# A change to a kernel

A Trainium2 kernel in raw Bass. Each change is traced through the code before it is run; then its result is given, and at the end why.

## The inputs

From the reference program:

~~~python
kernel_name = 'mk_flamingo_gated_d4_seqx_r4_63bc36'
~~~

The reference program's inputs, by name, type and shape:

~~~text
x: float32 [4, 1024, 256]
ctx_1024: float32 [4, 77, 256]
mask_BxSxS2_ik1: int32 [4, 1024, 77]
g_xattn: float32 [4]
g_ffn: float32 [4]
L0_xattn_Wq: float32 [256, 256]
L0_xattn_bq: float32 [256]
L0_xattn_Wk: float32 [256, 256]
L0_xattn_bk: float32 [256]
L0_xattn_Wv: float32 [256, 256]
L0_xattn_bv: float32 [256]
L0_xattn_Wo: float32 [256, 256]
L0_xattn_bo: float32 [256]
L0_ffn_prototypes: float32 [32, 256]
L0_ffn_B: float32 [32, 16, 256]
L0_ffn_A: float32 [32, 256, 16]
L0_ffn_bias: float32 [32, 256]
L0_ffn_temp: float32 []
L1_xattn_w_kv: float32 [256, 2048]
L1_xattn_w_q: float32 [256, 1024]
L1_xattn_w_out1: float32 [1024, 256]
L1_xattn_w_out2: float32 [256, 256]
L1_xattn_gamma: float32 [256]
L1_ffn_w_gate: float32 [1024, 256]
L1_ffn_w_up: float32 [1024, 256]
L1_ffn_w_down: float32 [256, 1024]
L2_xattn_Wk1: float32 [16, 256, 16]
L2_xattn_Wv1: float32 [16, 256, 16]
L2_xattn_Wq1: float32 [16, 256, 16]
L2_xattn_Wo1: float32 [256, 256]
L2_xattn_bo1: float32 [256]
L2_xattn_Wk2: float32 [16, 256, 16]
L2_xattn_Wv2: float32 [16, 256, 16]
L2_xattn_Wq2: float32 [16, 256, 16]
L2_xattn_Wo2: float32 [256, 256]
L2_xattn_bo2: float32 [256]
L2_xattn_Wf: float32 [256, 256]
L2_xattn_bf: float32 [256]
L2_xattn_g1: float32 [256]
L2_xattn_b1: float32 [256]
L2_xattn_g2: float32 [256]
L2_xattn_b2: float32 [256]
L2_xattn_g3: float32 [256]
L2_xattn_b3: float32 [256]
L2_ffn_router_indices: int32 [512, 2]
L2_ffn_routing_weights: float32 [512, 8]
L2_ffn_gate_up_proj: float32 [8, 256, 512]
L2_ffn_gate_up_proj_bias: float32 [8, 512]
L2_ffn_down_proj: float32 [8, 256, 256]
L2_ffn_down_proj_bias: float32 [8, 256]
L3_xattn_Wq: float32 [256, 256]
L3_xattn_bq: float32 [256]
L3_xattn_Wk: float32 [256, 256]
L3_xattn_bk: float32 [256]
L3_xattn_Wv: float32 [256, 256]
L3_xattn_bv: float32 [256]
L3_ffn_gate_kernel: float32 [256, 8]
L3_ffn_w0_kernel: float32 [8, 256, 512]
L3_ffn_w1_kernel: float32 [8, 256, 512]
L3_ffn_wo_kernel: float32 [8, 512, 256]
~~~

## The kernel

This version passes the check below. Parts that the changes do not touch are left out, as marked.

~~~python
from contextlib import ExitStack
import concourse.bass as bass
from concourse import mybir
import numpy as np
P = 128
D = 256
KD = D // P
B, S = 4, 1024
T = B * S // P
TB = S // P
CH = 4
CT = CH * P
# ... lines 13 to 40 left out
ZONE_B = 34 * 256
# ... lines 42 to 50 left out
    def up(self, n=1):
        self.k += n
        return self.base + self.k
# ... lines 54 to 70 left out
    def settle(self, eng):
        eng.sem_inc(self.settled[str(eng.engine)], 1)
# ... lines 73 to 78 left out
def wide(ap, shape):
    return ap.to_broadcast(shape)
# ... lines 81 to 88 left out
        block = ctx.enter_context(nc.Block())
        @block.sync
        def _(sp):
            sp.dma_start(chip.x[:, 0:CH * D].rearrange("p (t d) -> p t d", d=D), dram["x"][:, 0:CH, :]).then_inc(chip.loaded, 16)
            sp.dma_start(chip.ctxT[:], dram["ctxT"]).then_inc(chip.loaded, 16)
            chip.load(sp, ["L0_Wk"], dram)
            sp.dma_start(chip.headmask[:], dram["headmask"]).then_inc(chip.loaded, 16)
            for n, name in enumerate(COL):
                sp.dma_start(chip.cols[:, 2 * n:2 * n + 2], dram[name]).then_inc(chip.loaded, 16)
            chip.load(sp, ["L0_Wv", "L0_Wq"], dram)
            sp.dma_start(chip.x[:, CH * D:TB * D].rearrange("p (t d) -> p t d", d=D), dram["x"][:, CH:TB, :]).then_inc(chip.loaded, 16)
            sp.dma_start(raw_gates[:, 0:B], dram["g_xattn"].partition_broadcast(P)).then_inc(gates_in, 16)
            sp.dma_start(raw_gates[:, B:], dram["g_ffn"].partition_broadcast(P)).then_inc(gates_in, 16)
            sp.dma_start(chip.vec("L0_xattn_bo"), dram["L0_xattn_bo"].partition_broadcast(P)).then_inc(chip.loaded, 16)
            chip.load(sp, ["L0_Wo"], dram)
        @block.gpsimd
        def _(pool):
            nc.gpsimd.memset(chip.ident[:], 0.0).then_inc(zeroed, 1)
            nc.gpsimd.memset(chip.neghalf[:], -0.5)
            nc.gpsimd.memset(chip.half[:], 0.5)
            nc.gpsimd.memset(chip.ones[:], 1.0)
            pool.wait_ge(zeroed, 1)
            nc.gpsimd.affine_select(out=chip.ident[:], in_=chip.ident[:], compare_op=ALU.not_equal, fill=1.0,
                                    base=0, pattern=[[-1, P]], channel_multiplier=1)
            nc.gpsimd.iota(chip.iota[:], [[1, 32]], base=0, channel_multiplier=0,
                           allow_small_or_imprecise_dtypes=True)
        @block.scalar
        def _(act):
            act.wait_ge(gates_in, 32)
            nc.scalar.activation(chip.gates[:], raw_gates[:], ACT.Tanh)
def fold_stage(chip, dram):
    nc, w = chip.nc, chip.w
    scale, gate = 0.125, chip.gates[:, 1:2]
# ... lines 122 to 127 left out
        def sb(name, shape, dt=F32):
            return ctx.enter_context(nc.sbuf_tensor(f"L1_{name}", shape, dt))
# ... lines 130 to 134 left out
        xn, xT = sb("xn", [P, CH, D]), sb("xT", [P, 2, KD, CT])
# ... lines 136 to 138 left out
        stat, mv, ve = sb("stat", [P, 2, CH, 6]), sb("mv", [P, 2, CH, 2]), sb("ve", [P, 2, CH])
        rs, nm, nb = sb("rs", [P, 2, CH]), sb("nm", [P, 2, CH]), sb("nb", [P, 2, CH])
# ... lines 141 to 153 left out
        stats_done, rstd_done, xn_done = sem("stats_done"), sem("rstd_done"), sem("xn_done")
# ... lines 155 to 157 left out
        stats2_done, rstd2_done, norm2_done, x_done = sem("stats2_done"), sem("rstd2_done"), sem("norm2_done"), sem("x_done")
        dve_step, pool_step = sem("dve_step"), sem("pool_step")
        abs_done, sums_done, tern_done = sem("abs_done"), sem("sums_done"), sem("tern_done")
        block = ctx.enter_context(nc.Block())
        def batch_of(g):
            return B - 1 - g // 2
        def tile(g, i):
            t = batch_of(g) * TB + g % 2 * CH + i
            return chip.x[:, t * D:(t + 1) * D]
# ... lines 167 to 193 left out
        def _(sp):
            sp.wait_ge(s_full, 6 * UN)
            chip.settle(sp)
            chip.load(sp, WEIGHTS["L1F"], dram)
# ... lines 198 to 415 left out
            def link(ins):
                ins.then_inc(dve_step, 1)
                dve.wait_ge(dve_step, step.up())
# ... lines 419 to 490 left out
            def link(ins):
                ins.then_inc(pool_step, 1)
                pool.wait_ge(pool_step, step.up())
# ... lines 494 to 534 left out
    scale, gate = 0.25, chip.gates[:, 0:1]
# ... lines 536 to 538 left out
        def sb(name, shape, dt=F32):
            return ctx.enter_context(nc.sbuf_tensor(f"L0_{name}", shape, dt))
# ... lines 541 to 545 left out
        xn, xT = sb("xn", [P, CH, D]), sb("xT", [P, KD, CT])
# ... lines 547 to 553 left out
        stat, mv, rs, ve = sb("stat", [P, 2, CH, 6]), sb("mv", [P, 2, CH, 2]), sb("rs", [P, 2, CH]), sb("ve", [P, 2, CH])
# ... lines 555 to 560 left out
        stats_done, rstd_done, xn_done = sem("stats_done"), sem("rstd_done"), sem("xn_done")
# ... lines 562 to 564 left out
        x_done = sem("x_done")
        dve_step, pool_step = sem("dve_step"), sem("pool_step")
        block = ctx.enter_context(nc.Block())
# ... lines 568 to 585 left out
        def _(sp):
            def mask(b):
                if b:
                    sp.wait_ge(masks_done, b)
                sp.dma_start(mask_i[:], dram["mask"][:, b * TB:(b + 1) * TB, :]).then_inc(mask_in, 16)
            mask(0)
            for b in range(1, B):
                sp.dma_start(chip.x[:, b * TB * D:(b + 1) * TB * D].rearrange("p (t d) -> p t d", d=D),
                             dram["x"][:, b * TB:(b + 1) * TB, :]).then_inc(chip.followed, 16)
            chip.load(sp, WEIGHTS["L0F"], dram)
            for name in VEC[1:]:
                sp.dma_start(chip.vec(name), dram[name].partition_broadcast(P)).then_inc(chip.followed, 16)
            for b in range(1, B):
                mask(b)
# ... lines 600 to 788 left out
            def link(ins):
                ins.then_inc(dve_step, 1)
                dve.wait_ge(dve_step, step.up())
# ... lines 792 to 851 left out
            def link(ins):
                ins.then_inc(pool_step, 1)
                pool.wait_ge(pool_step, step.up())
# ... lines 855 to 902 left out
    scale = float(np.float32(1.0 / np.sqrt(np.float32(NC))))
# ... lines 904 to 908 left out
        def sb(name, shape, dt=F32):
            return ctx.enter_context(nc.sbuf_tensor(f"L2_{name}", shape, dt))
# ... lines 911 to 915 left out
        xn, xT = sb("xn", [P, CH, D]), sb("xT", [P, KD, CT])
# ... lines 917 to 922 left out
        stat, mv, ve = sb("stat", [P, 2, 2, CH, 6]), sb("mv", [P, 2, 2, CH, 2]), sb("ve", [P, 2, 2, CH])
        rs, nm, nb = (sb(n, [P, 2, 2, CH]) for n in ("rs", "nm", "nb"))
# ... lines 925 to 942 left out
        xn_done, ring_full, ring_free = sem("xn_done"), sem("ring_full"), sem("ring_free")
# ... lines 944 to 946 left out
        stats_done, rstd_done, n_done, c_done = sem("stats_done"), sem("rstd_done"), sem("n_done"), sem("c_done")
        z_done, stats2_done, rstd2_done, y_done, x_done = sem("z_done"), sem("stats2_done"), sem("rstd2_done"), sem("y_done"), sem("x_done")
# ... lines 949 to 951 left out
        dve_step, pool_step = sem("dve_step"), sem("pool_step")
        block = ctx.enter_context(nc.Block())
# ... lines 954 to 957 left out
        def tile(g, i):
            return chip.x[:, (CH * g + i) * D:(CH * g + i + 1) * D]
# ... lines 960 to 1219 left out
            def link(ins):
                ins.then_inc(dve_step, 1)
                dve.wait_ge(dve_step, step.up())
# ... lines 1223 to 1345 left out
            def link(ins):
                ins.then_inc(pool_step, 1)
                pool.wait_ge(pool_step, step.up())
# ... lines 1349 to 1467 left out
        done = sum(m * clamp(t + (phase - i) + (1 if self.order.index(i) < self.order.index(phase) else 0)) for i, m in enumerate(self.per) if m)
# ... lines 1469 to 1483 left out
        def sb(name, shape, dt=F32):
            return ctx.enter_context(nc.sbuf_tensor(f"L0F_{name}", shape, dt))
# ... lines 1486 to 1492 left out
        stat, mv, ve, rs = sb("stat", [P, 2, 6]), sb("mv", [P, 2, 2]), sb("ve", [P, 2]), sb("rs", [P, 2])
        xn, xT = sb("xn", [P, 2, D]), sb("xT", [P, 2, KD, P])
# ... lines 1495 to 1505 left out
        block = ctx.enter_context(nc.Block())
        @block.sync
        def _(sp):
            sp.dma_start(tinv[:], dram["L0F_temp"].partition_broadcast(P)).then_inc(s["temp_in"], 16)
            chip.load(sp, WEIGHTS["L1"], dram)
# ... lines 1511 to 1633 left out
            pool.sem_inc(s["x_done"], 2)
# ... lines 1635 to 1641 left out
                nc.gpsimd.tensor_tensor(rs[:, p:p + 1], ve[:, p:p + 1], chip.neghalf[:, 0:1], ALU.pow).then_inc(s["rstd_done"], 1)
# ... lines 1643 to 1663 left out
                nc.gpsimd.tensor_tensor(tile_of(chip, t), tile_of(chip, t), res[:, p, :], ALU.add).then_inc(s["x_done"], 1)
            none = lambda t, p: None
            pipelined(pool, [rstd, none, score, root, none, add], order=(3, 5, 2, 0))
def ternary_stage(chip, dram):
# ... lines 1668 to 1679 left out
    with ExitStack() as ctx:
        def sb(name, shape, dt=F32):
            return ctx.enter_context(nc.sbuf_tensor(f"L1F_{name}", shape, dt))
        def ps(name, shape, dt=F32):
            return ctx.enter_context(nc.psum_tensor(f"L1F_{name}", shape, dt))
        g_ps, u_ps = ps("gate_ps", [P, INNER]), ps("up_ps", [P, INNER])
# ... lines 1686 to 1697 stand in the diff
            return chip.x[:, t * D:(t + 1) * D]
        def cols(n):
            return slice(GROUPS[n].start, GROUPS[n].stop)
# ... lines 1701 to 1706 left out
        def _(sp):
            chip.load(sp, WEIGHTS["L2S"], dram)
        @block.tensor
        def _(pe):
            def turn_x(t):
# ... lines 1712 to 1773 left out
        def _(dve):
            step = Count(s["dve_step"])
            def ahead(stats, norms):
                for t in stats:
                    nc.vector.bn_stats(stat[:, t, :], tile(t)).then_inc(s["dve_step"], 1)
                    measured = step.up()
# ... lines 1780 to 1783 left out
                for t in norms:
                    dve.wait_ge(s["rstd_done"], group_of[t] + 1)
                    if t >= 8:
                        dve.wait_ge(s["xq_done"], t - 7)
                    nc.vector.tensor_scalar(xn[:, t % 8, :], tile(t), mv[:, t, 0:1], rs[:, t:t + 1], ALU.subtract, ALU.mult).then_inc(s["dve_step"], 1)
                    normed = step.up()
                if norms:
# ... lines 1791 to 1796 stand in the diff
                    dve.wait_ge(s["xT_full"], t - 1)
                nc.vector.tensor_scalar(xq[:, t % 2, :], xn[:, t % 8, :], ix[:, t:t + 1], ROUND, ALU.mult, ALU.add).then_inc(s["xq_done"], 1)
            def multiply(t):
                dve.wait_ge(s["silu_done"], t + 1)
                dve.wait_ge(s["u_full"], t + 1)
                nc.vector.tensor_tensor(h[:, t % 2, :], h[:, t % 2, :], u_ps[:], ALU.mult).then_inc(s["h_done"], 1)
                dve.wait_ge(s["h_done"], t + 1)
                nc.vector.tensor_reduce(ah[:, t:t + 1], h[:, t % 2, :], AX.X, ALU.max, apply_absolute_value=True).then_inc(s["ah_done"], 1)
# ... lines 1805 to 1808 left out
            for at in range(1, LAST):
# ... lines 1810 to 1815 stand in the diff
        def _(pool):
            step = Count(s["pool_step"])
            def link(ins):
                ins.then_inc(s["pool_step"], 1)
                pool.wait_ge(s["pool_step"], step.up())
            def rstd(n):
# ... lines 1822 to 1824 left out
                nc.gpsimd.tensor_tensor(rs[:, c], ve[:, c], chip.neghalf[:, c], ALU.pow).then_inc(s["rstd_done"], 1)
# ... lines 1826 to 1838 left out
                nc.gpsimd.tensor_tensor(s2[:, t:t + 1], ai[:, t:t + 1], us127[:, t:t + 1], ALU.mult).then_inc(s["s2_done"], 1)
            def add(t):
                pool.wait_ge(s["o_free"], t + 1)
                nc.gpsimd.tensor_tensor(tile(t), tile(t), res[:, t % 2, :], ALU.add).then_inc(s["x_done"], 1)
# ... lines 1843 to 1849 left out
            for at in range(1, LAST):
                if 0 <= at - 4 < T:
                    scale_h(at - 4)
                for n in SCALE_AT.get(at, ()):
# ... lines 1854 to 1859 stand in the diff
    nc, w = chip.nc, chip.w
    G, E = T // CH, 8
    KS = CH * NC
    gate, gate_f = chip.gates[:, 3:4], chip.gates[:, B + 2:B + 3]
    l_ps, consts = a["l_ps"], a["consts"]
    FC = 2
# ... lines 1866 to 1872 left out
    with ExitStack() as ctx:
        def sb(name, shape, dt=F32):
            return ctx.enter_context(nc.sbuf_tensor(f"L3_{name}", shape, dt))
        def ps(name):
            return ctx.enter_context(nc.psum_tensor(f"L3_{name}", [P, 512], F32))
        def sem(name):
            return ctx.enter_context(nc.semaphore(f"L3_{name}"))
        T_ps, D_ps = [ps(f"turn_ps{i}") for i in range(2)], [ps(f"o_ps{i}") for i in range(4)]
        s_ps = ps("s_ps")
# ... lines 1882 to 1891 left out
        stat, mv, ve = sb("stat", [P, 2, 2, CH, 6]), sb("mv", [P, 2, 2, CH, 2]), sb("ve", [P, 2, CH])
        rs, nm, nb = sb("rs", [P, 2, 2, CH]), sb("nm", [P, 2, CH]), sb("nb", [P, 2, CH])
        wgu, wdn = a["w1"], a["wo"][:, 0:KD, :]
        work = a["wo"][:, KD:2 * KD, :].rearrange("p k n -> p (k n)")
        gated, sig, up, hT = (work[:, n * FC * CT:(n + 1) * FC * CT].rearrange("p (c t) -> p c t", c=FC) for n in range(4))
# ... lines 1897 to 1904 left out
        stat0, mv0, ve0, rs0 = sb("stat0", [P, CH, 6]), sb("mv0", [P, CH, 2]), sb("ve0", [P, CH]), sb("rs0", [P, CH])
# ... lines 1906 to 1909 left out
        p_copied, x_done, l_full = sem("p_copied"), sem("x_done"), sem("l_full")
# ... lines 1911 to 1914 left out
        sig_done, h_done, routed_done = sem("sig_done"), sem("h_done"), sem("routed_done")
        dve_step, x_out, xn_out = sem("dve_step"), sem("x_out"), [sem(f"xn_out{i}") for i in range(2)]
        block = ctx.enter_context(nc.Block())
        def tile(g, n):
            t = GROUP[g] * CH + n
            return chip.x[:, t * D:(t + 1) * D]
# ... lines 1921 to 2229 left out
            def link(ins):
                ins.then_inc(dve_step, 1)
                dve.wait_ge(dve_step, step.up())
# ... lines 2233 to 2432 left out
def self_stage(chip, dram):
# ... lines 2434 to 2437 left out
    KR = 6 * HD
    MR = KR + 2
# ... lines 2440 to 2464 left out
    with ExitStack() as ctx:
        def sb(name, shape, dt=F32):
            return ctx.enter_context(nc.sbuf_tensor(f"L2S_{name}", shape, dt))
        def ps(name, shape, dt=F32):
            return ctx.enter_context(nc.psum_tensor(f"L2S_{name}", shape, dt))
        s_ps = [ps(f"s_ps{i}", [P, S]) for i in range(2)]
# ... lines 2471 to 2473 left out
        stat, mv, ve, rs = sb("stat", [P, TB, 6]), sb("mv", [P, TB, 2]), sb("ve", [P, TB]), sb("rs", [P, TB])
        stat_y, mv_y, ve_y, rs_y = sb("stat_y", [P, TB, 6]), sb("mv_y", [P, TB, 2]), sb("ve_y", [P, TB]), sb("rs_y", [P, TB])
        xn = sb("xn", [P, TB, D])
        xT = sb("xT", [P, KD, S])
        rest = sb("rest", [P, 512])
        part = sb("part", [P, 2, 3, S], BF16)
        q6 = sb("q6", [MR, 2, 2, 4, 512], BF16)
        k6 = sb("k6", [MR, 2, 4, S], BF16)
# ... lines 2482 to 2486 left out
        xres = behind[:, 2 * S:].rearrange("p (t d) -> p t d", d=D)
# ... lines 2488 to 2495 left out
        ready = sb("ready", [P, 1])
# ... lines 2497 to 2504 left out
        block = ctx.enter_context(nc.Block())
        def nothing(*a):
            pass
        def self_walk(first, more, begin=nothing, unit=nothing, peak=nothing, turn_max=nothing, values=nothing, copy_out=nothing, turn_out=nothing,
# ... lines 2509 to 2512 left out
            for q in range(QUADS):
                peaks = list(range(NP)) if q + 1 < QUADS or more else []
                for st in range(NS):
# ... lines 2516 to 2568 left out
                    done = (q, st - 2) if st > 1 else (q - 1, NS - 2 + st)
                    if done[0] >= 0 or not first:
                        values(*done)
                        if done[1] in (TB // 2 - 1, NS - 1):
                            copy_out(done[0], STEPS[done[1]][0])
        def last_walk(values=nothing, copy_out=nothing, turn_out=nothing, spread=nothing):
            spread()
            values(QUADS - 1, NS - 2)
# ... lines 2577 to 2584 stand in the diff
                turn_x(c)
            for c in range(2):
                for f in range(2):
                    project(0, c, f)
# ... lines 2589 to 2599 left out
        def uses_of_r(first, more):
            uses = []
            self_walk(first, more, turn_max=lambda q, half: uses.append(("m", q, half)), turn_out=lambda q, c: uses.append(("o", q, c)),
                      turn_x=lambda n: uses.append(("x", n)), project=lambda n, half: uses.append(("p", n)) if half else None,
# ... lines 2604 to 2740 left out
        def _(pe):
# ... lines 2742 to 2758 left out
            def loaded(b, q, n):
# ... lines 2760 to 2763 left out
            def max_turned(q, half):
                nc.tensor.transpose(r_ps[0:16, 0:P], mx[:, q % 2, half].rearrange("p h i -> p (h i)"), chip.ident[:]).then_inc(s["r_full"], 1)
            def prologue():
                def turn_x(c):
# ... lines 2768 to 2774 stand in the diff
                        pe.wait_ge(s["act_pre"], 2 * c + 2)
# ... lines 2776 to 2782 left out
                def first_v(t):
# ... lines 2784 to 2790 left out
                def peak(q, n):
# ... lines 2792 to 2796 left out
                def turn_max(q, half):
# ... lines 2798 to 2804 left out
            def batch(b, first, more):
                r = Uses(b, first, more)
                def peak(q, n):
# ... lines 2808 to 2928 left out
        def _(act):
# ... lines 2930 to 2932 left out
            def copy(dst, src, done):
                nc.scalar.activation(dst, src, ACT.Copy).then_inc(s[done], 1)
            def rows_of_v(t, n):
                return v[:, t:t + n, 0:H * VC].rearrange("p t (h c) -> p t h c", c=VC)[:, :, :, 0:HD]
            def copied_out(b, q, c, read):
                act.wait_ge(s["pv_done"], NS * QUADS * b + NS * q + (TB // 2 if c == 0 else NS) + NS + 1)
                if read is not None:
# ... lines 2940 to 2947 stand in the diff
                        copy(xT[:, f, c * 512:(c + 1) * 512], s_ps[f][:, c * 512:(c + 1) * 512], "act_pre")
                def project(m, c, f):
# ... lines 2950 to 2954 left out
                def first_v(t):
# ... lines 2956 to 2962 left out
            def batch(b, first, more):
# ... lines 2964 to 2978 left out
                def turn_x(n):
# ... lines 2980 to 3008 left out
        def _(dve):
# ... lines 3010 to 3012 left out
            dve.sem_inc(s["y_done"], 4)
# ... lines 3014 to 3029 left out
            def out_scaled(b, q, c, full):
                dve.wait_ge(s["r_full"], full)
                o = r_ps[:].rearrange("p (i h d) -> p i h d", i=4, h=4)
                nc.vector.reciprocal(rc[:], o[:, :, :, HD]).then_inc(s["rc_done"], 1)
                dve.wait_ge(s["rc_done"], 2 * QUADS * b + 2 * q + c + 1)
                at = 4 * (q % QUADS) * HD
                dst = att[:, 4 * c:4 * c + 4, at:at + 4 * HD].rearrange("p i (h d) -> p i h d", h=4)
# ... lines 3037 to 3055 stand in the diff
                    cols, mid, split, number = slice(c * 512, (c + 1) * 512), ("mid_low", "mid_done")[c], ("split_low", "split_done")[c], 2 * m + f + 1
                    dve.wait_ge(s["act_pre"], (5, 11)[m] + (2, 3)[m] * c + f)
                    nc.vector.tensor_tensor(first_rest[:, f, cols], projected(m, c, f), part[:, f, 0, cols], ALU.subtract).then_inc(s["rest_done"], 1)
                    dve.wait_ge(s["rest_done"], n)
                    nc.vector.tensor_copy(part[:, f, 1, cols], first_rest[:, f, cols]).then_inc(s[mid], 1)
                    dve.wait_ge(s[mid], number)
                    nc.vector.tensor_tensor(part[:, f, 2, cols], first_rest[:, f, cols], part[:, f, 1, cols], ALU.subtract).then_inc(s[split], 1)
                def peak(q, n):
# ... lines 3064 to 3070 stand in the diff
                def peak(q, n):
                    largest(q, n, NP * QUADS * b + NP * q + n)
                def turn_max(q, half):
                    if q or not first:
# ... lines 3075 to 3078 left out
                def norm_stats(n):
                    for i in range(4 * n, 4 * n + 4):
                        ins = nc.vector.bn_stats(stat[:, i, :], chip.x[:, bass.ds((TB * nb + i) * D, D)])
                    ins.then_inc(s["stat_done"], 1)
                def rstd():
# ... lines 3084 to 3088 left out
                def norm(n):
# ... lines 3090 to 3094 left out
                def project(n, k):
# ... lines 3096 to 3155 left out
            def epilogue():
                r = Uses(B - 1, False, False)
                def spread():
                    for i in range(4):
                        ins = nc.vector.bn_aggr(chip.tail[:, i, :], stat_y[:, i, :])
                def turn_out(q, c):
                    out_scaled(B - 1, q, c, r.full(("o", q, c)))
                last_walk(spread=spread, turn_out=turn_out)
# ... lines 3164 to 3169 stand in the diff
            nc.gpsimd.affine_select(out=cmask[:], in_=cmask[:], compare_op=ALU.is_ge, fill=BIG, base=0,
                                    pattern=[[-1, P]], channel_multiplier=1).then_inc(s["const_done"], 1)
            pool.wait_ge(s["const_done"], 1)
            pool.sem_inc(s["masked"], 4 * TB)
            pool.sem_inc(s["scaled"], 4)
            def power(out, var, spread, eps, ready, number, added, done, t=slice(0, TB)):
                pool.wait_ge(s[ready], number)
                chip.settle(pool)
                nc.gpsimd.tensor_scalar(var[:, t], spread[:, t, 1], eps, None, ALU.add).then_inc(s[added], 1)
                pool.wait_ge(s[added], number)
                nc.gpsimd.tensor_tensor(out[:, t], var[:, t], chip.neghalf[:, t], ALU.pow).then_inc(s[done], 1)
            def send_rows(q, half, full):
                pool.wait_ge(s["r_dve"], full)
                chip.settle(pool)
                for p in range(2):
                    nc.gpsimd.dma_start(q6[KR + p:KR + p + 1, q % 2, half].rearrange("o h (i t) -> o (h i) t", t=P),
# ... lines 3186 to 3192 stand in the diff
                def project(m, c, f):
                    if m or not f:
                        return
                    cols = slice(c * 512, (c + 1) * 512)
# ... lines 3197 to 3213 left out
                def turn_max(q, half):
                    send_rows(q, half, 2 + PAD_DVE)
                first_walk(rstd=rstd, project=project, turn_max=turn_max)
            def batch(b, first, more):
# ... lines 3218 to 3224 left out
                                                pattern=[[1, P]], channel_multiplier=-1).then_inc(s["masked"], 1)
# ... lines 3226 to 3234 stand in the diff
                    power(rs, ve, mv, 1e-5, "stats_done", b + 2, "ve_done", "rstd_done")
                def rstd_y():
                    power(rs_y, ve_y, mv_y, 1e-6, "stats_y_done", b, "ve_y_done", "rstd_y_done")
                def scale(g):
# ... lines 3239 to 3251 left out
def mixture_stage(chip, dram):
    nc = chip.nc
    E, F = 8, 512
    FK = F // P
    BLOCKS = T * P * 2 // P + E - 1
    NJ = BLOCKS + 1
    TE = T * E
    with ExitStack() as outer, ExitStack() as routing:
        def keep(name, shape, dt=F32):
            return outer.enter_context(nc.sbuf_tensor(f"L3F_{name}", shape, dt))
        w0 = chip.arena[:, 0:KD * E * F].rearrange("p (k n) -> p k n", k=KD)
        w1, wo = keep("w1", [P, KD, E * F]), keep("wo", [P, FK, E * D])
        wg, table, rows = keep("wg", [P, KD, E]), keep("table", [1, NJ], I32), keep("rows", [P, 3, NJ], I32)
        before, ranked, tri = keep("before", [P, P]), keep("before_b", [P, P], BF16), keep("tri_b", [P, 2, T + 1, E], BF16)
        ones_b, iota_r, jota, steps, rev = keep("ones_b", [P, P], BF16), keep("iota_r", [P, P]), keep("jota", [P, NJ]), keep("steps", [P, T]), keep("rev", [P, E])
        code, pad, zeros = keep("code", [P, 2 * T], I16), keep("pad", [P, 1]), keep("zeros", [P, D])
        trif = chip.arena[:, ARENA - 2 * (T + 1) * E:ARENA].rearrange("p (c t e) -> p c t e", c=2, t=T + 1)
        l_ps = routing.enter_context(nc.psum_tensor("L3F_l_ps", [P, 512], F32))
# ... lines 3270 to 3298 left out
def place_tokens(chip, dram, a):
    nc = chip.nc
    E, NJ, l_ps = a["E"], a["NJ"], a["l_ps"]
    TE, PAIRS, PART = T * E, 2 * T, 16
    with ExitStack() as ctx:
        def sb(name, shape, dt=F32):
            return ctx.enter_context(nc.sbuf_tensor(f"L3R_{name}", shape, dt))
        def ps(name):
            return ctx.enter_context(nc.psum_tensor(f"L3R_{name}", [P, 512], F32))
        n_ps, c_ps, v_ps, sT_ps = ps("n_ps"), ps("c_ps"), ps("v_ps"), ps("sT_ps")
        top, is_top, ranked, first, hot = sb("top", [P, 2, T]), sb("is_top", [P, T, E]), sb("ranked", [P, T, E]), sb("first", [P, 2, T]), sb("hot", [P, 2, T, E])
        rest, both, counts = sb("rest", [P, T, E]), sb("both", [P, TE], BF16), sb("counts", [P, 2, P], BF16)
        over, blocks, tri8, upto, start = sb("over", [P, E, T]), sb("blocks", [P, E]), sb("tri8", [P, E, E]), sb("upto", [P, E]), sb("start", [P, E])
        place, picked, slot = sb("place", [P, T, E]), sb("picked", [P, 2, T, E]), sb("slot", [P, PAIRS])
        sloti, spot, line = sb("sloti", [P, PAIRS], I32), sb("spot", [P, PAIRS]), sb("line", [P, PAIRS])
        share, shareT = sb("share", [P, 2, T]), sb("shareT", [PAIRS, P])
        spots = chip.arena[:, ZONE_B + 6 * D:ZONE_B + 6 * D + PAIRS * P // 2].bitcast(BF16).rearrange("p (n r) -> p n r", n=PAIRS)
        lines = sb("lines", [P, PAIRS, NJ], BF16)
# ... lines 3317 to 3321 left out
        block = ctx.enter_context(nc.Block())
        @block.sync
        def _(sp):
            sp.dma_start(dram["out"][T * P:, :], a["zeros"][:]).then_inc(s["tables_out"], 16)
            sp.wait_ge(s["shareT_done"], 1)
            chip.settle(sp)
            sp.dma_start(dram["shares"].rearrange("(n p) o -> n (p o)", p=P), shareT[:]).then_inc(s["tables_out"], 16)
            sp.wait_ge(s["tables_out"], 32)
            sp.wait_ge(a["weights_in"], 48 * E)
        @block.tensor
        def _(pe):
            pe.wait_ge(s["picked_two"], 1)
            for c in range(2):
                mm = nc.tensor.matmul(n_ps[:, c * P:(c + 1) * P], both[:, c * P:(c + 1) * P], a["ones_b"][:], start=True, stop=True)
            mm.then_inc(s["counted"], 1)
            pe.wait_ge(s["copied"], 1)
            for c in range(2):
                nc.tensor.matmul(c_ps[:, 0:TE + E], counts[:, c, :], a["tri"][:, c, :, :].rearrange("p t e -> p (t e)"),
                                 start=(c == 0), stop=False, skip_group_check=True)
            nc.tensor.matmul(c_ps[:, 0:TE], a["before"][:], both[:], start=False, stop=True, skip_group_check=True).then_inc(s["placed"], 1)
            pe.wait_ge(s["share_done"], 1)
            nc.tensor.transpose(sT_ps[0:PAIRS, 0:P], share[:].rearrange("p k t -> p (k t)"), chip.ident[:]).then_inc(s["shareT_full"], 1)
            for n in range(PAIRS):
                if n % PART == 0:
                    pe.wait_ge(s["spots_done"], n // PART + 1)
                    pe.wait_ge(s["lines_done"], n // PART + 1)
                mm = nc.tensor.matmul(v_ps[:, 0:NJ], spots[:, n, :], lines[:, n, :], start=(n == 0), stop=(n == PAIRS - 1))
            mm.then_inc(s["found_full"], 1)
        @block.scalar
        def _(act):
            act.wait_ge(s["counted"], 1)
            nc.scalar.activation(counts[:].rearrange("p c m -> p (c m)"), n_ps[:, 0:2 * P], ACT.Copy).then_inc(s["copied"], 1)
            act.wait_ge(s["share_raw"], 1)
# ... lines 3355 to 3360 stand in the diff
            rev = wide(a["rev"][:].unsqueeze(1), [P, T, E])
            by_tile = lambda ap: wide(ap.unsqueeze(2), [P, T, E])
            def link(ins):
                ins.then_inc(s["dve_step"], 1)
                dve.wait_ge(s["dve_step"], step.up())
# ... lines 3366 to 3374 left out
            pick(1, rest[:])
# ... lines 3376 to 3381 stand in the diff
            link(nc.vector.tensor_tensor(tri8[:], tri8[:], wide(blocks[:].unsqueeze(1), [P, E, E]), ALU.mult))
            link(nc.vector.tensor_reduce(upto[:], tri8[:], AX.X, ALU.add))
            link(nc.vector.tensor_tensor(start[:], upto[:], blocks[:], ALU.subtract))
            link(nc.vector.scalar_tensor_tensor(out=place[:], in0=wide(start[:].unsqueeze(1), [P, T, E]), scalar=float(P),
                                                in1=c_ps[:, 0:TE].rearrange("p (t e) -> p t e", e=E), op0=ALU.mult, op1=ALU.add))
            link(nc.vector.tensor_tensor(picked[:], hot[:], wide(place[:].unsqueeze(1), [P, 2, T, E]), ALU.mult))
            link(nc.vector.tensor_reduce(slot[:].rearrange("p (k t) -> p k t", k=2), picked[:], AX.X, ALU.add))
            link(nc.vector.tensor_copy(sloti[:], slot[:]))
# ... lines 3390 to 3396 stand in the diff
                                        ALU.is_equal).then_inc(s["spots_done"], 1)
            def weigh(c):
                part = slice(c * PART, (c + 1) * PART)
                dve.wait_ge(s["spot_done"], c + 1)
                nc.vector.scalar_tensor_tensor(out=lines[:, part, :], in0=lines[:, part, :], scalar=0.0,
# ... lines 3402 to 3413 stand in the diff
                weigh(c)
            link(nc.vector.tensor_tensor(past[:], wide(a["jota"][0:1, :].unsqueeze(2), [1, NJ, E]), wide(upto[0:1, :].unsqueeze(1), [1, NJ, E]), ALU.is_ge))
# ... lines 3416 to 3425 left out
            link(nc.vector.tensor_tensor(rowf[:, 1, :], rowf[:, 1, :], late[:], ALU.add))
# ... lines 3427 to 3440 stand in the diff
    w0, w1, wo, table, rows = a["w0"], a["w1"], a["wo"], a["table"], a["rows"]
    AHEAD, BEHIND = 4, 7
    with ExitStack() as ctx:
        def sb(name, shape, dt=F32):
            return ctx.enter_context(nc.sbuf_tensor(f"L3B_{name}", shape, dt))
        def ps(name, shape):
            return ctx.enter_context(nc.psum_tensor(f"L3B_{name}", shape, F32))
# ... lines 3448 to 3450 left out
        xb, xT, y = sb("xb", [P, AHEAD, D]), sb("xT", [P, 2, KD, P]), sb("y", [P, AHEAD, D])
        share = sb("share", [P, 2 * AHEAD])
        si, h, hT = sb("si", [P, 2, F]), sb("h", [P, 2, F]), sb("hT", [P, 2, FK, P])
# ... lines 3454 to 3459 stand in the diff
            pipelined(eng, phases, n=BLOCKS, unroll=2 * AHEAD, ring=AHEAD)
        @block.gpsimd
        def _(pool):
# ... lines 3463 to 3473 stand in the diff
                    pool.wait_ge(added, 16 * j)
                chip.settle(pool)
                nc.gpsimd.indirect_dma_start(dram["out"], bass.IndirectOffsetOnAxis(rows[:, 1, j:j + 1], 0), y[:, j % AHEAD, :], None,
# ... lines 3477 to 3482 left out
            pool.wait_ge(added, 16 * BLOCKS)
# ... lines 3484 to 3490 stand in the diff
                mm.then_inc(s["xT_full"], 1)
            def up(j, q):
                pe.wait_ge(s["xT_free"], j + 2)
                pe.wait_ge(s["h_done"], j + 1)
                chip.settle(pe)
                e = pe.value_load(table[0:1, bass.ds(j, 1)], min_val=0, max_val=E - 1)
                for o, wt, done in ((g_ps, w0, "g_full"), (u_ps, w1, "u_full")):
                    for k in range(KD):
                        mm = nc.tensor.matmul(o[q % 2][:], xT[:, q % 2, k, :], wt[:, k, bass.ds(e * F, F)], start=(k == 0), stop=(k == KD - 1))
                    mm.then_inc(s[done], 1)
# ... lines 3501 to 3506 left out
            def down(j, q):
# ... lines 3508 to 3513 left out
                mm.then_inc(s["o_full"], 1)
            run(pe, [none, turn_x, up, turn_h, down, none])
        @block.scalar
# ... lines 3517 to 3522 stand in the diff
                    act.wait_ge(s["u_full"], j - 1)
                nc.scalar.activation(xT[:, q % 2, :, :].rearrange("p k t -> p (k t)"), xT_ps[:, 0:D], ACT.Copy).then_inc(s["xT_free"], 1)
            def gate(j, q):
                act.wait_ge(s["g_full"], j + 1)
                act.wait_ge(s["h_done"], j + 1)
                nc.scalar.activation(si[:, q % 2, :], g_ps[q % 2][:], ACT.Silu).then_inc(s["si_done"], 1)
            def copy_h(j, q):
                act.wait_ge(s["hT_full"], j + 1)
                if not (isinstance(j, int) and j < 2):
                    act.wait_ge(s["o_full"], j - 1)
                nc.scalar.activation(hT[:, q % 2, :, :].rearrange("p k t -> p (k t)"), hT_ps[:], ACT.Copy).then_inc(s["hT_free"], 1)
            run(act, [none, copy_x, gate, copy_h, none, none])
        @block.vector
        def _(dve):
            dve.sem_inc(s["h_done"], 2)
            dve.sem_inc(s["y_done"], 2)
            def mul(j, q):
                dve.wait_ge(s["si_done"], j + 1)
                dve.wait_ge(s["u_full"], j + 1)
                if not (isinstance(j, int) and j < 2):
                    dve.wait_ge(s["hT_full"], j - 1)
                nc.vector.tensor_tensor(h[:, q % 2, :], si[:, q % 2, :], u_ps[q % 2][:], ALU.mult).then_inc(s["h_done"], 1)
            def result(j, q):
# ... lines 3546 to 3551 stand in the diff
    with nc.Block() as block:
        @block.gpsimd
        def _(pool):
            numbers = sorted(set(nc.released_uncleared_semaphores))
            for n in numbers:
                if n - 1 not in numbers:
                    end = n
                    while end in numbers:
                        end += 1
                    pool.sem_clear(range(n, end))
def build(nc, dram):
    ctx = ExitStack()
    with ctx:
# ... lines 3565 to 3577 left out
        chip.loaded = ctx.enter_context(nc.semaphore("loaded"))
# ... lines 3579 to 3583 left out
        gate, up, low, high = bf16(TERN_AT, 2048), bf16(TERN_HIGH, 2048), bf16(TERN_AT + 1024, 1024), bf16(TERN_HIGH + 1024, 1024)
# ... lines 3585 to 3693 left out
~~~

## The check

Each version is built for the chip and then run in the instruction-level simulator with its race detector on. The run must end, and the outputs must be finite and agree with the reference within bounds. A version can fail by a data race, a semaphore race, a deadlock, NaN or inf, wrong values, a read of memory that it has not written, or a refusal by the build. The simulator fills memory that was never written with NaN and refuses most reads of bytes that still belong to an earlier tile.

## Change 1, to the kernel above

~~~diff
--- before.py
+++ after.py
@@ -1686,12 +1686,14 @@
         xT_ps, hT_ps, o_ps = ps("xT_ps", [P, 512]), ps("hT_ps", [P, INNER]), ps("o_ps", [P, 512])
         stat, mv, ve, rs = sb("stat", [P, T, 6]), sb("mv", [P, T, 2]), sb("ve", [P, T]), sb("rs", [P, T])
         xn, xq, xT = sb("xn", [P, 8, D]), sb("xq", [P, 2, D]), sb("xT", [P, 4, KD, P], BF16)
+        stat0, mv0, ve0, rs0 = sb("stat0", [P, TB, 6]), sb("mv0", [P, TB, 2]), sb("ve0", [P, TB]), sb("rs0", [P, TB])
+        first = chip.arena[:, ZONE_B + 14 * D:ZONE_B + 14 * D + TB * D].rearrange("p (t d) -> p t d", d=D)
         am, ax, ix, gs, us, us127 = (sb(n, [P, T]) for n in ("am", "ax", "ix", "gs", "us", "us127"))
         h, hq, hT = sb("h", [P, 2, INNER]), sb("hq", [P, 2, INNER]), sb("hT", [P, 2, IK, P], BF16)
         ah, most, ai, s2, ev = (sb(n, [P, T]) for n in ("ah", "most", "ai", "s2", "ev"))
         minus1, out_scale, ready, res = sb("minus1", [P, 4]), sb("out_scale", [P, 1]), sb("ready", [P, 1]), sb("res", [P, 2, D])
         names = """stats_done rstd_done xn_done ix_done xq_done xT_full xT_free g_full u_full silu_done
-            h_done ah_done s2_done hq_done hT_full hT_free o_full o_free x_done dve_step pool_step""".split()
+            h_done ah_done s2_done hq_done hT_full hT_free o_full o_free x_done first_stats first_ve first_rstd dve_step pool_step""".split()
         s = {n: ctx.enter_context(nc.semaphore(f"L1F_{n}")) for n in names}
         block = ctx.enter_context(nc.Block())
         def tile(t):
@@ -1791,6 +1793,18 @@
                     dve.wait_ge(s["dve_step"], normed)
                     for t in norms:
                         nc.vector.tensor_reduce(am[:, t:t + 1], xn[:, t % 8, :], AX.X, ALU.max, apply_absolute_value=True).then_inc(s["xn_done"], 1)
+            def first_stats(tiles):
+                dve.wait_ge(s["x_done"], TB)
+                for t in tiles:
+                    nc.vector.bn_stats(stat0[:, t, :], tile(t)).then_inc(s["dve_step"], 1)
+                    measured = step.up()
+                dve.wait_ge(s["dve_step"], measured)
+                for t in tiles:
+                    nc.vector.bn_aggr(mv0[:, t, :], stat0[:, t, :]).then_inc(s["first_stats"], 1)
+            def first_norm(tiles):
+                dve.wait_ge(s["first_rstd"], 1)
+                for t in tiles:
+                    nc.vector.tensor_scalar(first[:, t, :], tile(t), mv0[:, t, 0:1], rs0[:, t:t + 1], ALU.subtract, ALU.mult)
             def quantise(t):
                 dve.wait_ge(s["ix_done"], group_of[t] + 1)
                 if t >= 2:
@@ -1810,6 +1824,10 @@
                 if at - 1 < T:
                     quantise(at - 1)
                 ahead(STATS_AT.get(at, ()), NORM_AT.get(at, ()))
+                if at in range(24, 28):
+                    first_stats(range(2 * at - 48, 2 * at - 46))
+                if at in range(30, 34):
+                    first_norm(range(2 * at - 60, 2 * at - 58))
                 if 0 <= at - 3 < T:
                     multiply(at - 3)
         @block.gpsimd
@@ -1854,6 +1872,11 @@
                     scale_x(n)
                 for n in RSTD_AT.get(at, ()):
                     rstd(n)
+                if at == 28:
+                    pool.wait_ge(s["first_stats"], TB)
+                    nc.gpsimd.tensor_scalar(ve0[:], mv0[:, :, 1], 1e-5, None, ALU.add).then_inc(s["first_ve"], 1)
+                    pool.wait_ge(s["first_ve"], 1)
+                    nc.gpsimd.tensor_tensor(rs0[:], ve0[:], chip.neghalf[:, 0:TB], ALU.pow).then_inc(s["first_rstd"], 1)
                 if 0 <= at - 7 < T:
                     add(at - 7)
 def front_stage(chip, dram, a):
@@ -2577,8 +2600,7 @@
             values(QUADS - 1, NS - 1)
             copy_out(QUADS - 1, 1)
             turn_out(QUADS - 1, 1)
-        def first_walk(norm_stats=nothing, rstd=nothing, norm=nothing, turn_x=nothing, project=nothing, first_v=nothing, peak=nothing, turn_max=nothing):
-            norm_stats()
+        def first_walk(rstd=nothing, norm=nothing, turn_x=nothing, project=nothing, first_v=nothing, peak=nothing, turn_max=nothing):
             rstd()
             norm()
             for c in range(2):
@@ -2768,7 +2790,7 @@
                     pe.wait_ge(s["xn_done"], 4 * c + 4)
                     for dh in range(KD):
                         for i in range(4 * c, 4 * c + 4):
-                            mm = nc.tensor.transpose(s_ps[dh][:, i * P:(i + 1) * P], xn[:, i, dh * P:(dh + 1) * P], chip.ident[:])
+                            mm = nc.tensor.transpose(s_ps[dh][:, i * P:(i + 1) * P], xres[:, i, dh * P:(dh + 1) * P], chip.ident[:])
                         mm.then_inc(s["pre_full"], 1)
                 def project(m, c, f):
                     if not m:
@@ -2940,8 +2962,6 @@
                     act.wait_ge(s["r_full"], read)
                 copy(oT[:], o_ps[:], "o_copied")
             def prologue():
-                nc.scalar.activation(k6[KR:MR].rearrange("p a h s -> p (a h s)"), wide(chip.neghalf[KR:MR, 0:1], [MR - KR, 8 * S]), ACT.Copy,
-                                     scale=0.0, bias=1.0).then_inc(s["k_ones"], 1)
                 def turn_x(c):
                     for f in range(2):
                         act.wait_ge(s["pre_full"], 2 * c + f + 1)
@@ -3037,19 +3057,9 @@
                 nc.vector.tensor_tensor(dst, o[:, :, :, 0:HD], wide(rc[:].unsqueeze(3), [P, 4, 4, HD]), ALU.mult).then_inc(s["r_dve"], 1)
             def prologue():
                 step = Count(s["dve_step"])
-                def norm_stats():
-                    for i in range(TB):
-                        ins = nc.vector.bn_stats(stat[:, i, :], chip.x[:, i * D:(i + 1) * D])
-                    ins.then_inc(s["dve_step"], 1)
-                    dve.wait_ge(s["dve_step"], step.up())
-                    for i in range(TB):
-                        ins = nc.vector.bn_aggr(mv[:, i, :], stat[:, i, :])
-                    ins.then_inc(s["stats_done"], 1)
                 def norm():
-                    dve.wait_ge(s["rstd_done"], 1)
-                    for i in range(TB):
-                        nc.vector.tensor_scalar(xn[:, i, :], chip.x[:, i * D:(i + 1) * D], mv[:, i, 0:1], rs[:, i:i + 1],
-                                                ALU.subtract, ALU.mult).then_inc(s["xn_done"], 1)
+                    dve.sem_inc(s["stats_done"], 1)
+                    dve.sem_inc(s["xn_done"], TB)
                     nc.vector.memset(v[:], 1.0).then_inc(s["ones_done"], 1)
                 def project(m, c, f):
                     n = 4 * m + 2 * c + f + 1
@@ -3064,7 +3074,7 @@
                     largest(q, n, n)
                 def turn_max(q, half):
                     max_rows(0, R_USES + 2 + PAD_ACT + PAD_DVE, 1)
-                first_walk(norm_stats=norm_stats, norm=norm, project=project, peak=peak, turn_max=turn_max)
+                first_walk(norm=norm, project=project, peak=peak, turn_max=turn_max)
             def batch(b, first, more):
                 r = Uses(b, first, more)
                 nb = b + 1
@@ -3164,6 +3174,7 @@
             all_batches(dve, prologue, batch, epilogue)
         @block.gpsimd
         def _(pool):
+            nc.gpsimd.memset(k6[KR:MR], 1.0).then_inc(s["k_ones"], 1)
             nc.gpsimd.memset(cmask[:], 0.0)
             nc.gpsimd.tensor_copy(identb[:], chip.ident[:]).then_inc(s["pool_step"], 1)
             pool.wait_ge(s["pool_step"], 1)
@@ -3186,7 +3197,8 @@
                                         mrow[:, half, p, :]).then_inc(s[f"mrow_in{half}"], 16)
             def prologue():
                 def rstd():
-                    power(rs, ve, mv, 1e-5, "stats_done", 1, "ve_done", "rstd_done")
+                    for n, done in (("ve_done", 1), ("rstd_done", 1), ("res_done", 4)):
+                        pool.sem_inc(s[n], done)
                     pool.wait_ge(s["xn_done"], TB)
                     nc.gpsimd.tensor_scalar(shift[:], chip.vec("L2_xattn_b3"), 1.0, chip.gates[:, 2:3], ALU.mult, ALU.mult).then_inc(s["pool_step"], 1)
                     pool.wait_ge(s["pool_step"], 2)
@@ -3226,9 +3238,10 @@
                 def turn_max(q, half):
                     send_rows(q, half, r.dve(r.order.index(("m", q, half)) + 1))
                 def keep(g):
+                    if first:
+                        return
                     pool.wait_ge(s["xn_done"], TB * b + TB)
-                    if not first:
-                        pool.wait_ge(s["y_done"], 4 * b + g + 1)
+                    pool.wait_ge(s["y_done"], 4 * b + g + 1)
                     chip.settle(pool)
                     nc.gpsimd.tensor_copy(xres[:, 2 * g:2 * g + 2, :], xn[:, 2 * g:2 * g + 2, :]).then_inc(s["res_done"], 1)
                 def rstd():
@@ -3355,6 +3368,12 @@
             nc.scalar.activation(share[:, 1, :], share[:, 1, :], ACT.Exp).then_inc(s["ratio_done"], 1)
             act.wait_ge(s["shareT_full"], 1)
             nc.scalar.activation(shareT[:], sT_ps[0:PAIRS, 0:P], ACT.Copy).then_inc(s["shareT_done"], 1)
+            act.wait_ge(s["line_done"], 1)
+            chip.settle(act)
+            for n in range(PAIRS):
+                ins = nc.scalar.activation(lines[:, n, :], a["jota"][:], ACT.Square, bias=line[:, n:n + 1], scale=1.0)
+                if n % PART == PART - 1:
+                    ins.then_inc(s["spot_done"], 1)
         @block.vector
         def _(dve):
             step = Count(s["dve_step"])
@@ -3376,6 +3395,12 @@
             nc.vector.tensor_tensor(both[:].rearrange("p (t e) -> p t e", e=E), hot[:, 0, :, :], hot[:, 1, :, :], ALU.add).then_inc(s["picked_two"], 1)
             nc.vector.tensor_tensor(share[:, 1, :], top[:, 1, :], top[:, 0, :], ALU.subtract).then_inc(s["share_raw"], 1)
             link(nc.vector.tensor_tensor(tri8[:], wide(chip.iota[:, 0:E].unsqueeze(2), [P, E, E]), wide(chip.iota[:, 0:E].unsqueeze(1), [P, E, E]), ALU.is_ge))
+            dve.wait_ge(s["ratio_done"], 1)
+            link(nc.vector.tensor_scalar(share[:, 0, :], share[:, 1, :], 1.0, None, ALU.add))
+            link(nc.vector.reciprocal(share[:, 0, :], share[:, 0, :]))
+            link(nc.vector.tensor_tensor(share[:, 1, :], share[:, 0, :], share[:, 1, :], ALU.mult))
+            nc.vector.tensor_scalar(share[:].rearrange("p k t -> p (k t)"), share[:].rearrange("p k t -> p (k t)"), 1.0, chip.gates[:, B + 3:B + 4],
+                                    ALU.mult, ALU.mult).then_inc(s["share_done"], 1)
             dve.wait_ge(s["placed"], 1)
             link(nc.vector.tensor_tensor(over[:], wide(c_ps[:, TE:TE + E].unsqueeze(2), [P, E, T]), wide(a["steps"][:].unsqueeze(1), [P, E, T]), ALU.is_gt))
             link(nc.vector.tensor_reduce(blocks[:], over[:], AX.X, ALU.add))
@@ -3390,7 +3415,7 @@
             link(nc.vector.tensor_scalar(sloti[:], sloti[:], P - 1, None, ALU.bitwise_and))
             link(nc.vector.tensor_copy(spot[:], sloti[:]))
             link(nc.vector.tensor_tensor(line[:], slot[:], spot[:], ALU.subtract))
-            nc.vector.tensor_scalar(line[:], line[:], 1.0 / P, None, ALU.mult).then_inc(s["line_done"], 1)
+            nc.vector.tensor_scalar(line[:], line[:], -1.0 / P, None, ALU.mult).then_inc(s["line_done"], 1)
             def spread(c):
                 part = slice(c * PART, (c + 1) * PART)
                 nc.vector.tensor_tensor(spots[:, part, :], wide(a["iota_r"][:].unsqueeze(1), [P, PART, P]), wide(spot[:, part].unsqueeze(2), [P, PART, P]),
@@ -3402,12 +3427,6 @@
                                                in1=wide(a["code"][:, part].bitcast(BF16).unsqueeze(2), [P, PART, NJ]),
                                                op0=ALU.is_equal, op1=ALU.mult).then_inc(s["lines_done"], 1)
             spread(0)
-            dve.wait_ge(s["ratio_done"], 1)
-            link(nc.vector.tensor_scalar(share[:, 0, :], share[:, 1, :], 1.0, None, ALU.add))
-            link(nc.vector.reciprocal(share[:, 0, :], share[:, 0, :]))
-            link(nc.vector.tensor_tensor(share[:, 1, :], share[:, 0, :], share[:, 1, :], ALU.mult))
-            nc.vector.tensor_scalar(share[:].rearrange("p k t -> p (k t)"), share[:].rearrange("p k t -> p (k t)"), 1.0, chip.gates[:, B + 3:B + 4],
-                                    ALU.mult, ALU.mult).then_inc(s["share_done"], 1)
             weigh(0)
             for c in range(1, PAIRS // PART):
                 spread(c)
@@ -3427,14 +3446,6 @@
             nc.vector.tensor_scalar(rowf[:, 0, :], late[:], 0.0, None, ALU.max)
             link(nc.vector.tensor_scalar(rowf[:, 2, :], token[:], 0.0, None, ALU.max))
             nc.vector.tensor_copy(a["rows"][:], rowf[:])
-        @block.gpsimd
-        def _(pool):
-            pool.wait_ge(s["line_done"], 1)
-            chip.settle(pool)
-            for c in range(PAIRS // PART):
-                part = slice(c * PART, (c + 1) * PART)
-                nc.gpsimd.tensor_tensor(lines[:, part, :], wide(a["jota"][:].unsqueeze(1), [P, PART, NJ]), wide(line[:, part].unsqueeze(2), [P, PART, NJ]),
-                                        ALU.subtract).then_inc(s["spot_done"], 1)
 def expert_blocks(chip, dram, a):
     nc = chip.nc
     E, F, FK, NJ, BLOCKS = a["E"], a["F"], a["FK"], a["NJ"], a["BLOCKS"]
@@ -3454,6 +3465,7 @@
         names = "xT_full xT_free g_full u_full si_done h_done hT_full hT_free o_full y_done".split()
         s = {n: ctx.enter_context(nc.semaphore(f"L3B_{n}")) for n in names}
         loaded, added = [chip.queued[f"gathered{q}"] for q in range(AHEAD)], chip.queued["scattered0"]
+        shared, ready = [chip.queued[f"gathered{AHEAD + q}"] for q in range(AHEAD)], sb("ready", [P, 1])
         block = ctx.enter_context(nc.Block())
         none = lambda j, q: None
         def run(eng, phases):
@@ -3463,11 +3475,12 @@
             def gather(j):
                 if j >= AHEAD:
                     pool.wait_ge(s["xT_full"], j - AHEAD + 1)
+                    pool.wait_ge(shared[j % AHEAD], 16 * (j // AHEAD))
                     chip.settle(pool)
                 nc.gpsimd.indirect_dma_start(xb[:, j % AHEAD, :], None, dram["rows"], bass.IndirectOffsetOnAxis(rows[:, 0, j:j + 1], 0)
                                              ).then_inc(loaded[j % AHEAD], 16)
                 nc.gpsimd.indirect_dma_start(share[:, j % (2 * AHEAD):j % (2 * AHEAD) + 1], None, dram["shares"],
-                                             bass.IndirectOffsetOnAxis(rows[:, 2, j:j + 1], 0)).then_inc(loaded[j % AHEAD], 16)
+                                             bass.IndirectOffsetOnAxis(rows[:, 2, j:j + 1], 0)).then_inc(shared[j % AHEAD], 16)
             def scatter(j):
                 pool.wait_ge(s["y_done"], j + 3)
                 if j >= 1:
@@ -3484,7 +3497,7 @@
         @block.tensor
         def _(pe):
             def turn_x(j, q):
-                pe.wait_ge(loaded[q % AHEAD], (j - q) * (32 // AHEAD) + 32 * (q // AHEAD) + 32)
+                pe.wait_ge(loaded[q % AHEAD], (j - q) * (16 // AHEAD) + 16 * (q // AHEAD) + 16)
                 pe.wait_ge(s["xT_free"], j + 1)
                 for k in range(KD):
                     mm = nc.tensor.transpose(xT_ps[:, k * P:(k + 1) * P], xb[:, q % AHEAD, k * P:(k + 1) * P], chip.ident[:])
@@ -3517,6 +3530,7 @@
         def _(act):
             act.sem_inc(s["xT_free"], 1)
             act.sem_inc(s["hT_free"], 1)
+            nc.scalar.activation(ready[:], chip.neghalf[:, 0:1], ACT.Silu)
             def copy_x(j, q):
                 act.wait_ge(s["xT_full"], j + 1)
                 if not (isinstance(j, int) and j < 2):
@@ -3546,6 +3560,7 @@
                 dve.wait_ge(s["o_full"], j + 1)
                 if not (isinstance(j, int) and j < AHEAD):
                     dve.wait_ge(added, (j - AHEAD + 1) * 16)
+                dve.wait_ge(shared[q % AHEAD], (j - q) * (16 // AHEAD) + 16 * (q // AHEAD) + 16)
                 nc.vector.tensor_scalar(y[:, q % AHEAD, :], o_ps[q % 2][:, 0:D], share[:, q:q + 1], None, ALU.mult).then_inc(s["y_done"], 1)
             run(dve, [none, none, mul, none, result, none])
 def clear_semaphores(nc):
~~~

### Trace

1. Hunks in order.
- a. Ternary stage: new `stat0, mv0, ve0, rs0`, view `first` in `chip.arena`, semaphores `first_stats, first_ve, first_rstd`.
- b. DVE `first_stats`, `first_norm`, called at `at` 24..27 and 30..33.
- c. Pool at `at == 28`: `ve0`, `rs0`.
- d. `first_walk` loses `norm_stats`; PE `turn_x` reads `xres` instead of `xn`.
- e. `k6[KR:MR]` fill moves from ACT to a Pool memset, still raising `k_ones`.
- f. DVE `norm` and Pool `rstd` become bare `sem_inc` (`stats_done` 1, `xn_done` 8, `ve_done` 1, `rstd_done` 1, `res_done` 4); `keep` returns when `first`.
- g. `place_tokens`: `lines` filled by ACT Square with bias `line`, negated; `share` chain moves earlier; Pool block removed.
- h. `expert_blocks`: `shared` semaphores `gathered4..7`, new waits, ACT warm-up into `ready`.

2. Loops of b and c. T = 32, TB = 8. `first_stats` covers tiles 0,1 at 24, up to 6,7 at 27: eight increments of `first_stats`, and Pool waits for 8. `first_norm` covers 0,1 at 30 and 6,7 at 33; `LAST` is left out, but `add(at - 7)` for t = 31 needs at = 38 in Pool's loop. `dve.wait_ge(s["x_done"], TB)`: `add(t)` raises `x_done` for t = 0..7 by at = 14, so tiles 0..7 are final before being read. The printed lines show no pre-increment of this stage's `x_done`. `bn_aggr` waits on `measured`; `ve0` to `rs0` has `first_ve`; `first_norm` waits on `first_rstd`, which follows `first_stats` = 8, so `mv0` is complete. Cycle check: Pool at 28 needs DVE at 27; DVE at 27 needs Pool's `scale_x` and `rstd` results scheduled by tables left out. DVE at 30 needs Pool at 28. No printed cycle.

3. Who writes the bytes PE now reads as `xres`? `first` is arena columns 8704 + 3584 = 12288 to 14336. `xres = behind[:, 2 * S:]` starts 2048 into `behind`, whose definition is left out; the two coincide only if `behind` starts at arena column 10240 = ZONE_B + 6·D, an offset the kernel uses for `spots`. If `behind` is that arena view, both names are `chip.arena` and the stage boundary orders them. Does 12288..14336 meet the ternary weights (`TERN_AT`, `TERN_HIGH`) or the `WEIGHTS["L2S"]` load that SP issues unwaited in this stage? Those offsets are not printed. Since the self stage already holds L2S weights and `xres` together, the L2S load cannot overlap `xres`; the ternary weights remain unresolved.

4. Self stage counts. The first increments of `stats_done`, `ve_done`, `rstd_done` keep the later `power(..., b + 2, ...)` numbers. `res_done` gets 4, matching four `keep(g)` copies of two tiles each. PE waits `xn_done` ≥ 4c + 4, met by the single jump to 8. Batch 0's `norm(n)` writes `xn` for batch 1, which nothing of batch 0 now reads. For b = 1, `keep` waits `xn_done` ≥ 16 and `y_done` ≥ 4 + g + 1, as before; this orders the overwrite of `xres` after its batch-0 readers on DVE, long after PE's prologue.

5. Is any of these `sem_inc` unordered with a wait? `dve.sem_inc(s["xn_done"], TB)` precedes DVE's own later increments in queue order, so waits for 4 and 8 can only be met by it. `ve_done`, `rstd_done`, `res_done` are raised by Pool alone. `stats_done` 1 now has no waiter; the wait for 2 needs both increments. Closed.

6. Hunk e. `k6` is `[MR, ...]` BF16 with `KR = 6 * HD`; from `o` viewed as i=4, h=4 with a column `HD`, and MR ≤ 128, HD = 16 gives KR = 96, a quadrant start, two partitions. SBUF is legal for Pool. The memset covers 8192 elements per partition. Neighbours: `memset(cmask)` touches other bytes. `k_ones` still reaches 1, and its waiter lies in omitted lines. The removed ACT instruction carried no wait with it.

7. Removed DVE waits. `norm_stats` used `step.up()`; `step` is still created and no printed prologue line uses it afterwards; `step = Count(s["dve_step"])` starts from a base, so later counts shift together unless omitted lines in `batch` use fixed numbers on `dve_step`. Those are left out. Pool's `pool_step` 2 is unchanged. The Pool `shift` still waits `xn_done` ≥ 8.

8. Hunk g, values. `line` becomes −(slot − spot)/128, an exact integer. ACT computes `(jota + line)²`, zero exactly where `jota` equals the block number; `weigh` tests `is_equal` 0.0, and nonzero squares up to 71² stay nonzero in BF16. The Trainium skill, "ScalarE: Activation LUTs", gives Square a 1 ULP budget and a pointer bias `[128,1]` as allowed. PAIRS = 64, PART = 16: `spot_done` rises at n = 15, 31, 47, 63, and `weigh(c)` waits c + 1. Only the last of 16 instructions increments; the passing code relies on the same engine's FIFO for DVE, and the Trainium skill, "PSUM — Partial Sum Buffer", states ScalarE's queue is strict FIFO. Each n writes disjoint bytes.

9. Hunk g, order. Does ACT deadlock behind `shareT_full`? PE: `placed`, then waits `share_done`, transposes. DVE now raises `share_done` before waiting on `placed`, needing only `ratio_done`, which needs `counted` and `share_raw`. ACT then copies `shareT`, waits `line_done`, which DVE reaches after `placed`. No cycle; the move of the share chain is what removes one. `share[:, 1, :]` read follows `ratio_done`. Bank question: ACT reads `sT_ps`, DVE reads `c_ps`, PE writes `sT_ps`, separate tensors. With the link chain no longer after `spread(0)`, `spots` is read only by PE under `spots_done`; `weigh(0)` touches `lines`. The removed Pool block's only wait was on `line_done`; that wait and `settle` are both kept on ACT.

10. Hunk h, counts. `loaded[r]` now gets 16 per gather. j = 0: wait 16. j = 5, q = 5: 16 + 16 = 32, second gather on slot 1. j = 8, q = 0: 32 + 16 = 48, third on slot 0. j = 70, q = 6: 256 + 16 + 16 = 288 = 16·18, correct. The same formula serves `shared`. Can two DMAs mix on `shared[r]`? Gather j waits `shared[j % 4]` ≥ 16·(j // 4), so the earlier one has landed. Can gather j + 4 raise it before DVE's wait for j passes? It can, as `result(j)` trails `turn_x(j)` by three phases, but the threshold is crossed only by DMA j, since Pool waited on exactly that value before issuing. The overwrite of `share` slot j % 8 keeps its old ordering through `scatter`'s `y_done` wait.

11. Do `gathered4..7` exist in `chip.queued`? The build lines are left out and the diff does not touch them. The names `gathered{q}` and `scattered0` suggest a family; whether it has eight members is not printed. A missing key would stop the build. `ready` is a fresh `[P, 1]` tile written once from `neghalf`.

12. Weighing. No fault follows from printed lines. Open points are the overlap of `first` with `xres` and ternary weights, and the keys of step 11. The riskiest printed access is `first_stats` reading `tile(t)` that Pool rewrites, closed by `dve.wait_ge(s["x_done"], TB)`. The forecast is a pass.

Verdict before the run: it passes the check (chance of passing: 66 in 100).

### Result

The version failed with a data race.

~~~text
RaceCondition: Serialization hazard (Pool instruction with Q7 core 0 writing SBUF partitions 96-111 then Pool instruction with Q7 core 6 writing SBUF partitions 96-111): the earlier instruction is Pool instruction #889 and engine Pool is only synchronized with Pool instructions through #888 when the current instruction issues; two Q7 cores both reading, or both writing, the same 16 SBUF partitions at the same time can corrupt data and hang the Pool engine (seen on trn2 hardware). Make the Pool engine wait for the earlier instruction's completion before it issues the current one.
Earlier instruction:
I-19153 :  PL Memset out=[dt.bfloat16@L2S_k6_set+786432:[[8192, 2], [1, 8192]]] mode=Const constant=16256  update:S[L2S_k_ones]++1
Current instruction:
I-19154 :  PL Memset out=[dt.bfloat16@L2S_cmask_set:[[128, 128], [1, 128]]] mode=Const constant=0 
~~~

## Trying a fix

The message names two adjacent Pool memsets, the earlier being instruction #889. `nc.gpsimd.memset(k6[KR:MR], 1.0)` covers two partitions from 96: offset 786432 over row 8192 is 96. The Q7 cores are counted from the operand's start partition, so core 0 writes within partitions 96-111. `memset(cmask[:], 0.0)` starts at partition 0, where core 6 serves 96-111. Pool is synchronized only through #888, so both cores may write that group together; disjoint bytes do not help. Hunk e's added memset sets this off. The repair can supply a wait for its completion before `cmask` is issued. `k_ones` already signals it, so waiting there needs no new count and also covers every later Pool instruction. No other printed Pool compute operand starts above partition 0.

~~~diff
--- before.py
+++ after.py
@@ -3176,4 +3176,5 @@
         def _(pool):
             nc.gpsimd.memset(k6[KR:MR], 1.0).then_inc(s["k_ones"], 1)
+            pool.wait_ge(s["k_ones"], 1)
             nc.gpsimd.memset(cmask[:], 0.0)
             nc.gpsimd.tensor_copy(identb[:], chip.ident[:]).then_inc(s["pool_step"], 1)
~~~

The wait lets `cmask` issue only after the `k6` memset has completed on all cores, which closes the reported pair. The memset raises `k_ones` itself and depends on no other engine, so no cycle arises, and a wait takes nothing from the count. The remaining risk is a fault hidden behind this one: the place of `first` against the ternary weights, a fixed `dve_step` number in left-out lines, or the keys `gathered4` to `gathered7`. A pass is more likely. Chance of passing: 84 in 100.

The patched version passed the check.

The run confirms that waiting on `k_ones` clears the reported pair and that no other fault hid behind it in the simulator; the patched version was not run on a chip. The patch is a cure. It gives up only the overlap of the `k6` fill with the Pool work behind it. Filling `k6` after the `const_done` wait would also part it from `cmask`, but would need its own completion wait before the next Pool compute instruction.

## Why change 1 failed

The deciding rule comes from the message: two Q7 cores must not write the same 16 partitions at once, even at different bytes. By the Trainium skill, "GPSIMD Engine Reference", consecutive Pool instructions are no barrier between cores. In the passing kernel ACT filled these rows, so Pool had no such pair. The message adds that the hazard was seen on trn2 hardware.

The trace in hindsight. Step 6 reached the pair and dismissed it: "Neighbours: `memset(cmask)` touches other bytes." It assumed that disjoint bytes make two back-to-back Pool instructions safe, and did not ask which Q7 core serves each. The step had already found "KR = 96, a quadrant start, two partitions", and the diff shows that Pool does not wait on `k_ones`. Step 12 thus named the wrong riskiest access.

Steps 3 and 11 left open points on which the patched version, with the same lines, showed no fault. Step 9 is also wrong to say that the move of the share chain removes a cycle: at its old place, after `spread(0)` and before `weigh(0)`, the chain waits only on `ratio_done`, which ACT raises before it waits on `shareT_full`, so no cycle existed there either.

To carry over. The Q7 cores are counted from each operand's start partition, so two GpSimd compute instructions whose operands start at different partitions can put different cores on the same 16 partitions. When a change makes such a pair, adjacent or not, check that Pool waits for the earlier one's completion before it issues the later one; different bytes do not close the question.
